# A change to a kernel

A Trainium2 kernel in Tile for eight cores. Each change is traced through the code before it is run; then its result is given, and at the end why.

## The kernel

This version passes the check below.

~~~python
import numpy as np
import concourse.bass as bass
import concourse.tile as tile
from concourse import mybir
BF = mybir.dt.bfloat16
F32 = mybir.dt.float32
U32 = mybir.dt.uint32
I32 = mybir.dt.int32
F16 = mybir.dt.float16
ACT = mybir.ActivationFunctionType
ALU = mybir.AluOpType
AX = mybir.AxisListType
NE = 24
def input_shard_spec():
    return {"L0_attn_x": (("core_a", "core_b", "hbm"), None, None)}
def _tables():
    import ml_dtypes
    bf = ml_dtypes.bfloat16
    p = np.arange(128)
    ident = np.eye(128, dtype=np.float32)
    bones = (p[:, None] // 8 == p[None, :] // 8).astype(np.float32)
    sel = np.zeros((128, 128), np.float32)
    sel[p % 32 == 0, :] = 1.0
    mask = np.stack([((p // 8) % 4 == j) for j in range(4)], 1).astype(np.float32)
    pos = np.arange(256, dtype=np.float32)[:, None]
    ids = np.arange(64, dtype=np.float32)
    theta = (np.float32(10000.0) ** (-2.0 * ids) / 64).astype(np.float32)
    r = (pos * theta[None]).astype(np.float32)
    order = np.concatenate([np.arange(0, 256, 2), np.arange(1, 256, 2)])
    cos, sin = np.cos(r).T[:, order], np.sin(r).T[:, order]
    cs = np.zeros((128, 2, 256), np.float32)
    cs[0::2, 0] = cos
    cs[1::2, 0] = cos
    cs[0::2, 1] = -sin
    cs[1::2, 1] = sin
    iota = np.tile(np.arange(NE, dtype=np.float32)[None], (128, 1))
    half = np.stack([(p < 64), (p >= 64)], 1).astype(np.float32)
    f32c = np.concatenate([mask, iota, half], 1).astype(np.float32)
    lt = (p[:, None] < p[None, :]).astype(np.float32)
    ones = np.ones((128, 128), np.float32)
    le = np.where(p[:, None] < NE, np.tile(p[:, None].astype(np.float32), (1, 128)), 0.0)
    i64 = np.tile(np.arange(1, 65, dtype=np.float32)[None], (128, 1))
    i256 = np.tile(np.arange(1, 257, dtype=np.float32)[None], (128, 1))
    i8 = np.tile(np.arange(8, dtype=np.float32)[None], (128, 1))
    rr = np.zeros((128, 4, 12, 4), np.float32)
    rr[:, :, :, 0] = p[:, None, None]
    rr[:, :, :, 1] = 128.0 * np.arange(4)[None, :, None]
    bfa = ident.astype(bf)
    bfc = np.concatenate([bones, lt, ones, le, i64, i256, i8, rr.reshape(128, 192), sel], 1).astype(bf)
    i512 = np.tile(np.arange(512)[None], (128, 1)).astype(np.float16)
    return bfa, bfc, f32c, cs.astype(np.float16), i512
SAFE2 = (80.0 * 12.0) ** 2
NV = 8
def moe(nc, tc, cp, wp, d):
    I, lt, ones, le, i64, i256, i8c, half = (d[k] for k in ("I", "lt", "ones", "le", "i64", "i256", "i8c", "half"))
    Rt, cw, M12, Mk, gk, xn2, ident, i512, b1p, b2p, w1, w2, x1, mine = (d[k] for k in (
        "Rt", "cw", "M12", "Mk", "gk", "xn2", "ident", "i512", "b1p", "b2p", "w1", "w2", "x1", "mine"))
    V, T, S = nc.vector, nc.tensor, nc.scalar
    with tc.tile_pool(name="psX", bufs=2, space=bass.MemoryType.PSUM) as psX, \
            tc.tile_pool(name="psH", bufs=2, space=bass.MemoryType.PSUM) as psH, \
            tc.tile_pool(name="psY", bufs=1, space=bass.MemoryType.PSUM) as psY:
        prk = psX.tile([128, 4, NE], F32, tag="px", name="prk")
        for t in range(4):
            T.matmul(prk[:, t, :], lt, M12[:, t, 0:NE], start=True, stop=(t == 0))
            for u in range(t):
                T.matmul(prk[:, t, :], ones, M12[:, u, 0:NE], start=False, stop=(u == t - 1))
        pcn = psY.tile([128, 64], F32, tag="pi", name="pcn")
        for t in range(4):
            T.matmul(pcn[:, 0:1], M12[:, t, :], ones[:, 0:1], start=(t == 0), stop=(t == 3))
        rk1 = cp.tile([128, 4, NE], BF, name="rk1")
        V.scalar_tensor_tensor(rk1[:], prk[:], 1.0, M12[:, :, 0:NE], ALU.add, ALU.mult)
        nb = cp.tile([128, 2], F32, name="nb")
        V.tensor_scalar(nb[:, 0:1], pcn[:, 0:1], 1.0 / 32.0, -33.0 / 32.0 - 0.5 + 1.0 / 64.0, ALU.mult, ALU.add)
        V.tensor_scalar(nb[:, 0:1], nb[:, 0:1], 8388608.0, -8388608.0, ALU.add, ALU.add)
        V.tensor_scalar(nb[:, 0:1], nb[:, 0:1], 0.0, None, ALU.max)
        nbm = cp.tile([128, 1 + NE], BF, name="nbm")
        V.tensor_copy(nbm[:, 0:1], nb[:, 0:1])
        V.tensor_scalar(nbm[:, 1:], lt[:, 0:NE], nb[:, 0:1], None, ALU.mult)
        pst = psY.tile([128, 64], F32, tag="pi", name="pst")
        T.matmul(pst[:, 0:1], lt, nbm[:, 0:1], start=True, stop=True)
        T.matmul(pst[:, 1:1 + NE], ones, nbm[:, 1:], start=True, stop=True)
        T.matmul(pst[:, 32:33], ones, nbm[:, 0:1], start=True, stop=True)
        se = cp.tile([128, 2], F32, name="se")
        V.tensor_copy(se[:, 0:1], pst[:, 0:1])
        V.tensor_tensor(se[:, 1:2], pst[:, 0:1], nb[:, 0:1], ALU.add)
        ntot = cp.tile([128, 1], I32, name="ntot")
        V.tensor_scalar(ntot[:], pst[:, 32:33], float(-NV), 0.0, ALU.add, ALU.max)
        st63 = cp.tile([128, NE], F32, name="st63")
        V.tensor_scalar(st63[:], pst[:, 1:1 + NE], 32.0, -63.0, ALU.mult, ALU.add)
        Eb = cp.tile([128, NV], BF, name="Eb")
        Eb2 = cp.tile([128, NV], BF, name="Eb2")
        V.tensor_scalar(Eb2[:], i8c, se[:, 1:2], None, ALU.is_lt)
        V.scalar_tensor_tensor(Eb[:], i8c, se[:, 0:1], Eb2[:], ALU.is_ge, ALU.mult)
        pei = psY.tile([128, 64], F32, tag="pi", name="pei")
        T.matmul(pei[:, 0:NV], le, Eb[:], start=True, stop=True)
        eid = cp.tile([1, NV], I32, name="eid")
        V.tensor_copy(eid[:], pei[0:1, 0:NV])
        w1o = cp.tile([128, NV, 512], BF, name="w1o")
        w2o = cp.tile([128, NV, 4, 128], BF, name="w2o")
        for q in range(NV // 4):
            _, vals = nc.values_load_multi_w_load_instructions(eid[0:1, 4 * q:4 * q + 4], engines=[mybir.EngineType.SP], min_val=0, max_val=NE - 1,
                                                               skip_runtime_bounds_check_because="one-hot times iota of 24 is in 0..23")
            for k in range(4):
                nc.sync.dma_start(out=w1o[:, 4 * q + k, :], in_=I["w1"][bass.ds(vals[k], 1)].rearrange("o d f -> d (o f)"))
                nc.sync.dma_start(out=w2o[:, 4 * q + k], in_=I["w2"][bass.ds(vals[k], 1)].rearrange("o (p c) d -> p (o c) d", c=4))
        acc = psY.tile([128, 4, 128], F32, tag="acc", name="acc")
        tcw = psX.tile([128, 4, 128], BF, tag="px", name="tcw")
        for t in range(4):
            T.transpose(tcw[:, t, :], cw[:, t, :], ident)
        cwT = cp.tile([128, 4, 128], BF, name="cwT")
        V.tensor_copy(cwT[:], tcw[:])
        for t in range(4):
            T.matmul(acc[:, t, :], cwT[:, t, :], b2p[:], start=(t == 0), stop=True, skip_group_check=True)
        v1 = cp.tile([128, 4, NE], F32, name="v1")
        V.tensor_tensor(v1[:], prk[:], st63[:, None, :].to_broadcast([128, 4, NE]), ALU.add)
        V.scalar_tensor_tensor(v1[:], prk[:], 64.0, v1[:], ALU.is_ge, ALU.mult)
        pk = cp.tile([128, 8], F32, name="pk")
        v2 = cp.tile([128, 2, 4, NE], F32, name="v2")
        V.tensor_tensor(v2[:], Mk[:], v1[:, None].to_broadcast([128, 2, 4, NE]), ALU.mult)
        V.tensor_reduce(pk[:], v2[:].rearrange("p k t e -> p (k t) e"), AX.X, ALU.add)
        def ffn(nblk, bw, Ehot, w1f, w2f, xg, tokid, gate, base):
            per = nblk // 2
            hTs = []
            for G in range(2):
                ph = psH.tile([128, per, 4, bw], F32, tag="ph", name="ph")
                for c in range(4):
                    T.matmul(ph[:, :, c, :], b1p[:].rearrange("p (f c) -> p c f", c=4)[:, c, :], Ehot[:, G * per:(G + 1) * per, None].to_broadcast([128, per, bw]),
                             start=(c == 0), stop=True, skip_group_check=True)
                for i in range(per):
                    for c in range(4):
                        T.matmul(ph[:, i, c, :], w1f(G * per + i, c), xg[:, G * 128 + i * bw:G * 128 + (i + 1) * bw],
                                 start=False, stop=True, skip_group_check=True)
                hT = wp.tile([128, per, 4, bw], BF, tag="hT", name="hT", bufs=4)
                S.activation(hT[:], ph[:], ACT.Gelu)
                hTs.append(hT)
            py = psY.tile([128, 2, 128], F32, tag="py", name="py")
            for G in range(2):
                for i in range(per):
                    for c in range(4):
                        T.matmul(py[i * bw:(i + 1) * bw, G, :], hTs[G][:, i, c, :], w2f(G * per + i, c), start=(c == 0), stop=(c == 3),
                                 tile_position=(0, i * bw))
            yb = wp.tile([128, 2, 128], BF, tag="yb", name="yb")
            S.copy(yb[:], py[:])
            for G in range(2):
                C = wp.tile([128, 512], BF, tag="C", name="C", bufs=4)
                V.tensor_scalar(C[:], i512[:], tokid[:, G:G + 1], gate[:, G:G + 1], ALU.is_equal, ALU.mult)
                for t in range(4):
                    T.matmul(acc[:, t, :], C[:, t * 128:(t + 1) * 128], yb[:, G, :], start=False, stop=True, skip_group_check=True)
        w1v = w1[:].rearrange("p e (f c) -> p e c f", c=4)
        w1ov = w1o[:].rearrange("p e (f c) -> p e c f", c=4)
        for ch in range(6):
            Pm = wp.tile([128, 4, 4, 64], BF, tag="Pm", name="Pm", bufs=3)
            for t in range(4):
                V.tensor_tensor(Pm[:, t], i64[:, None, :].to_broadcast([128, 4, 64]), rk1[:, t, 4 * ch:4 * ch + 4, None].to_broadcast([128, 4, 64]), ALU.is_equal)
            px = psX.tile([128, 256], F32, tag="px", name="px")
            pi = psY.tile([128, 64], F32, tag="pi", name="pi")
            Pf = Pm[:].rearrange("p t e r -> p t (e r)")
            for t in range(4):
                T.matmul(px[:], xn2[:, t, :], Pf[:, t, :], start=(t == 0), stop=(t == 3))
            for G in range(2):
                for t in range(4):
                    T.matmul(pi[:, 4 * G:4 * G + 4], Pf[:, t, G * 128:(G + 1) * 128], Rt[:, t, 2 * ch + G, :], start=(t == 0), stop=(t == 3))
            xg = wp.tile([128, 256], BF, tag="xg", name="xg")
            V.tensor_copy(xg[:], px[:])
            inf = wp.tile([128, 2, 4], F32, tag="inf", name="inf")
            V.tensor_copy(inf[:], pi[:, 0:8].rearrange("p (g c) -> p g c", g=2))
            tg = wp.tile([128, 2, 2], F32, tag="tg", name="tg")
            V.tensor_tensor(tg[:, 0, :], inf[:, :, 0], inf[:, :, 1], ALU.add)
            V.tensor_scalar(tg[:, 1, :], inf[:, :, 2], half[:, 0:1], None, ALU.mult)
            V.scalar_tensor_tensor(tg[:, 1, :], inf[:, :, 3], half[:, 1:2], tg[:, 1, :], ALU.mult, ALU.add)
            ffn(4, 64, ident[:, 4 * ch:4 * ch + 4], lambda i, c: w1v[:, 4 * ch + i, c, :], lambda i, c: w2[:, 4 * ch + i, c, :], xg, tg[:, 0], tg[:, 1], 256 * ch)
        Po = wp.tile([128, 8, 256], BF, tag="Po", name="Po")
        for q in range(8):
            V.tensor_scalar(Po[:, q, :], i256, pk[:, q:q + 1], None, ALU.is_equal)
        Ro = cp.tile([128, 8, 4], BF, name="Ro")
        nc.gpsimd.tensor_copy(Ro[:, :, 0:2], Rt[:, :, 0, 0:2][:, None].to_broadcast([128, 2, 4, 2]))
        nc.gpsimd.tensor_copy(Ro[:, :, 2], gk[:].rearrange("p k t -> p (k t)"))
        px = psX.tile([128, 256], F32, tag="px", name="px")
        pi = psY.tile([128, 64], F32, tag="pi", name="pi")
        for q in range(8):
            T.matmul(px[:], xn2[:, q % 4, :], Po[:, q, :], start=(q == 0), stop=(q == 7))
        for G in range(2):
            for q in range(8):
                T.matmul(pi[:, 4 * G:4 * G + 3], Po[:, q, G * 128:(G + 1) * 128], Ro[:, q, 0:3], start=(q == 0), stop=(q == 7))
        xg = wp.tile([128, 256], BF, tag="xg", name="xg")
        V.tensor_copy(xg[:], px[:])
        tg = wp.tile([128, 2, 2], F32, tag="tg", name="tg")
        inf = wp.tile([128, 2, 4], F32, tag="inf", name="inf")
        V.tensor_copy(inf[:, :, 0:3], pi[:, 0:8].rearrange("p (g c) -> p g c", g=2)[:, :, 0:3])
        V.tensor_tensor(tg[:, 0, :], inf[:, :, 0], inf[:, :, 1], ALU.add)
        V.tensor_copy(tg[:, 1, :], inf[:, :, 2])
        ffn(NV, 32, Eb[:], lambda i, c: w1ov[:, i, c, :], lambda i, c: w2o[:, i, c, :], xg, tg[:, 0], tg[:, 1], 1536)
        V.tensor_tensor(mine[:], x1[:], acc[:], ALU.add)
def kernel(tc, ins, outs):
    nc = tc.nc
    I = {k.replace("L0_attn_", "").replace("L0_ffn_", ""): v for k, v in ins.items()}
    bfa_np, bfc_np, f32c_np, cs_np, i512_np = _tables()
    bfa_d = nc.inline_tensor(bfa_np, name="bfa")
    bfc_d = nc.inline_tensor(bfc_np, name="bfc")
    f32c_d = nc.inline_tensor(f32c_np, name="f32c")
    cs_d = nc.inline_tensor(cs_np, name="cs")
    i512_d = nc.inline_tensor(i512_np, name="i512")
    V, T, S, G = nc.vector, nc.tensor, nc.scalar, nc.gpsimd
    from contextlib import ExitStack
    with ExitStack() as st:
        cp = st.enter_context(tc.tile_pool(name="const", bufs=1))
        wp = st.enter_context(tc.tile_pool(name="work", bufs=2))
        def row(v):
            return v.rearrange("(o d) -> o d", o=1)
        WP = cp.tile([128, 3, 128], BF, name="WP")
        WC = cp.tile([128, 3, 128], BF, name="WC")
        wd = cp.tile([128, 128], BF, name="wd")
        BG = cp.tile([128, 128 + NE], BF, name="BG")
        b1p = cp.tile([128, 512], BF, name="b1p")
        b2p = cp.tile([128, 128], BF, name="b2p")
        nh = cp.tile([128, 4], F32, name="nh")
        M12 = cp.tile([128, 4, 128], BF, name="M12")
        cw = cp.tile([128, 4, 128], BF, name="cw")
        vaug = cp.tile([128, 4, 16, 9], BF, name="vaug")
        V.memset(WP[:, 2, :], 0.0)
        V.memset(nh[:, 0:2], -0.5)
        V.memset(nh[:, 2:4], float(np.e))
        V.memset(WP[64:128, 0, :], 0.0)
        V.memset(WC[:], 0.0)
        V.memset(BG[:], 0.0)
        V.memset(vaug[:], 1.0)
        for t_ in (M12, cw, b1p, b2p):
            V.memset(t_[:], 0.0)
        x_sb = cp.tile([128, 2, 2, 128], BF, name="x_sb")
        ident_t = cp.tile([128, 128], BF, name="ident_sb")
        cs = cp.tile([128, 2, 256], F16, name="cs_sb")
        f32c = cp.tile([128, 6 + NE], F32, name="f32c_sb")
        bfc = cp.tile([128, bfc_np.shape[1]], BF, name="bfc_sb")
        wo = cp.tile([128, 128], BF, name="wo")
        gw = cp.tile([128, NE], BF, name="gw")
        i512 = cp.tile([128, 512], F16, name="i512_sb")
        w1 = cp.tile([128, NE, 512], BF, name="w1")
        w2 = cp.tile([128, NE, 4, 128], BF, name="w2")
        SP = nc.sync
        SP.dma_start(out=x_sb[:, 0], in_=I["x"][0].rearrange("(p q) d -> p q d", q=2))
        S.dma_start(out=ident_t[:], in_=bfa_d[:, :])
        SP.dma_start(out=wd[:, 0:64], in_=I["Wd_q_w"][:, :])
        S.dma_start(out=wd[:, 64:128], in_=I["Wd_kv_w"][:, :])
        def brow(r, c0, c1, n):
            G.dma_start(out=WP[r:r + 1, 2, c0:c1], in_=row(I[n]))
        brow(0, 0, 64, "Wd_q_b")
        brow(0, 64, 128, "Wd_kv_b")
        SP.dma_start(out=WP[:, 1, :], in_=I["Wk_r_w"][:, :])
        S.dma_start(out=WP[0:64, 0, :], in_=I["Wq_r_w"][:, :])
        brow(4, 0, 128, "Wk_r_b")
        brow(2, 0, 128, "Wq_r_b")
        SP.dma_start(out=cs[:], in_=cs_d[:, :, :])
        S.dma_start(out=WC[0:64, 0, :], in_=I["Wu_q_w"][:, :])
        brow(3, 0, 128, "Wu_k_b")
        SP.dma_start(out=WC[64:128, 1, :], in_=I["Wu_k_w"][:, :])
        SP.dma_start(out=f32c[:], in_=f32c_d[:, :])
        SP.dma_start(out=x_sb[:, 1], in_=I["x"][1].rearrange("(p q) d -> p q d", q=2))
        SP.dma_start(out=WC[64:128, 2, :], in_=I["Wu_v_w"][:, :])
        SP.dma_start(out=bfc[:], in_=bfc_d[:, :])
        SP.dma_start(out=wo[:], in_=I["Wo_w"][:, :])
        SP.dma_start(out=gw[:], in_=I["gate_w"][:, :])
        SP.dma_start(out=b1p[0:NE, :], in_=I["b1"][:, :])
        SP.dma_start(out=b2p[0:NE, :], in_=I["b2"][:, :])
        SP.dma_start(out=i512[:], in_=i512_d[:, :])
        for q in range(6):
            e0 = q * 4
            SP.dma_start(out=w1[:, e0:e0 + 4, :], in_=I["w1"][e0:e0 + 4].rearrange("e d f -> d e f"))
            SP.dma_start(out=w2[:, e0:e0 + 4], in_=I["w2"][e0:e0 + 4].rearrange("e (p c) d -> p e c d", c=4))
        ident = ident_t[:]
        bones, lt, ones, le, i64, i256, i8c = (bfc[:, x:y] for x, y in ((0, 128), (128, 256), (256, 384), (384, 512), (512, 576), (576, 832), (832, 840)))
        rr = bfc[:, 840:1032].rearrange("p (t g c) -> p t g c", t=4, g=12)
        sel = bfc[:, 1032:1160]
        mask = f32c[:, 0:4]
        iota = f32c[:, 4:4 + NE]
        half = f32c[:, 4 + NE:6 + NE]
        Rt = cp.tile([128, 4, 12, 4], BF, name="Rt")
        Mk = cp.tile([128, 2, 4, NE], BF, name="Mk")
        gk = cp.tile([128, 2, 4], BF, name="gk")
        xn2 = cp.tile([128, 4, 128], BF, name="xn2")
        x1 = cp.tile([128, 4, 128], F32, name="x1")
        wsw = cp.tile([128, 3, 128], BF, name="wsw")
        s2 = WP[:].rearrange("p w (i two) -> p w i two", two=2)
        d2 = wsw[:].rearrange("p w (i two) -> p w i two", two=2)
        QT = cp.tile([128, 2, 256], BF, name="QT")
        KT = cp.tile([128, 2, 256], BF, name="KT")
        QM = cp.tile([128, 2, 4, 256], BF, name="QM")
        xn = cp.tile([128, 2, 2, 128], BF, name="xn")
        xnT = cp.tile([128, 2, 256], BF, name="xnT")
        ctT = cp.tile([128, 2, 256], BF, name="ctT")
        t12 = cp.tile([128, 2, 2, 2, 256], BF, name="t12")
        at = cp.tile([128, 2, 2, 4, 4, 8], BF, name="at")
        bnd = cp.tile([128, 2], F32, name="bnd")
        dummy = cp.tile([128, 1], F32, name="dummy")
        mv = cp.tile([128, 2, 2, 2], F32, name="mv")
        ve = cp.tile([128, 2, 2], F32, name="ve")
        vaug5 = vaug[:].rearrange("p t (g j) c -> p t g j c", j=4)
        D = bass.ds
        def ln_stats(src, w):
            for t in range(2):
                bs = wp.tile([128, 6], F32, tag="bs", name="bs", bufs=4)
                V.bn_stats(bs[:], src(t))
                V.bn_aggr(mv[:, w, t, :], bs[:])
            V.tensor_scalar(ve[:, w, :], mv[:, w, :, 1], 1e-5, None, ALU.add)
        def ln_apply(src, dst, w):
            rs = wp.tile([128, 2], F32, tag="rs", name="rs", bufs=4)
            G.tensor_tensor(rs[:], ve[:, w, :], nh[:, 0:2], ALU.pow)
            for t in range(2):
                V.tensor_scalar(dst(t), src(t), mv[:, w, t, 0:1], rs[:, t:t + 1], ALU.subtract, ALU.mult)
        ENG = mybir.EngineType
        with tc.tile_pool(name="psM", bufs=1, space=bass.MemoryType.PSUM) as psM, \
                tc.tile_pool(name="psO", bufs=1, space=bass.MemoryType.PSUM) as psO, \
                tc.tile_pool(name="psT", bufs=3, space=bass.MemoryType.PSUM) as psT:
            def m_tile(shape, dt, name):
                return psM.tile(shape, dt, tag="m", name=name)
            def bias(out, i, k, start):
                T.matmul(out, (WP, wsw)[k][:, 2, :], ident[:, i:i + 1].to_broadcast([128, 256]), start=start, stop=True, skip_group_check=True)
            def acc_mm(out, l, r, start=False):
                T.matmul(out, l, r, start=start, stop=True, skip_group_check=True)
            def evac(b, out, in_):
                if b == 0:
                    S.copy(out, in_)
                else:
                    V.tensor_copy(out, in_)
            fr = {}
            def F_tp(b):
                tp = m_tile([128, 2, 128], BF, "tp") if b else fr["tp0"]
                for t in range(2):
                    T.transpose(tp[:, t, :], xn[:, b, t, :], ident)
                V.tensor_copy(xnT[:, b], tp[:].rearrange("p a b -> p (a b)"))
            def F_ct(b, pct):
                bias(pct, 0, 0, True)
                acc_mm(pct, wd[:], xnT[:, b])
                evac(b, ctT[:, b], pct)
            def F_rk(b, prk):
                bias(prk[:, 0, :], 4, 0, True)
                bias(prk[:, 1, :], 4, 1, False)
                acc_mm(prk[:, 0, :], WP[:, 1, :], xnT[:, b])
                acc_mm(prk[:, 1, :], wsw[:, 1, :], xnT[:, b])
                V.tensor_tensor(t12[:, b, 1], prk, cs[:], ALU.mult)
            def F_rq(b, prq):
                bias(prq[:, 0, :], 2, 0, True)
                bias(prq[:, 1, :], 2, 1, False)
                acc_mm(prq[:, 0, :], WP[:, 0, :], ctT[:, b])
                acc_mm(prq[:, 1, :], wsw[:, 0, :], ctT[:, b])
                V.tensor_tensor(t12[:, b, 0], prq, cs[:], ALU.mult)
            def F_pc(b, pc):
                bias(pc[:, 1, :], 3, 0, True)
                acc_mm(pc[:, 1, :], WC[:, 1, :], ctT[:, b])
                bias(pc[:, 0, :], 1, 0, False)
                acc_mm(pc[:, 0, :], WC[:, 0, :], ctT[:, b])
                for s in range(2):
                    acc_mm(pc[:, 1, :], ident, t12[:, b, 1, s, :])
                for s in range(2):
                    acc_mm(pc[:, 0, :], ident, t12[:, b, 0, s, :])
                if b == 0:
                    V.tensor_scalar(QM[:, b, 0, :], pc[:, 0, :], mask[:, 0:1], None, ALU.mult)
                evac(b, KT[:, b], pc[:, 1, :])
                evac(b, QT[:, b], pc[:, 0, :])
                for j in range(1 if b == 0 else 0, 4):
                    V.tensor_scalar(QM[:, b, j, :], QT[:, b], mask[:, j:j + 1], None, ALU.mult)
            def F_v(b):
                pv = m_tile([128, 2, 128], F32, "pv")
                for t in range(2):
                    acc_mm(pv[:, t, :], ident[:, 5:6].to_broadcast([128, 128]), WP[:, 2, :], start=(t == 0))
                    acc_mm(pv[:, t, :], ctT[:, b, t * 128:(t + 1) * 128], WC[:, 2, :])
                V.tensor_copy(vaug[:, 2 * b:2 * b + 2, :, 0:8], pv[:].rearrange("p t (h d) -> p t h d", d=8))
            def bound(b):
                sq = wp.tile([128, 2, 256], BF, tag="sq", name="sq")
                G.tensor_tensor(sq[:, 0, :], QT[:, b], QT[:, b], ALU.mult)
                G.tensor_tensor(sq[:, 1, :], KT[:, b], KT[:, b], ALU.mult)
                pb = m_tile([128, 2, 256], F32, "pb")
                acc_mm(pb[:].rearrange("p a b -> p (a b)"), bones, sq[:].rearrange("p a b -> p (a b)"), start=True)
                mm = wp.tile([128, 2], F32, tag="mm", name="mm")
                V.tensor_reduce(mm[:], pb[:], AX.X, ALU.max)
                V.tensor_tensor(bnd[:, b:b + 1], mm[:, 0:1], mm[:, 1:2], ALU.mult)
            def st_mms(kt, qm, psts, nm=None):
                if nm is not None:
                    for g in range(4):
                        r = slice(32 * g, 32 * g + 32)
                        T.matmul(psts[g // 2][:, g % 2, :, :], sel[r, :], nm[r, None, :].to_broadcast([32, 2, 256]), start=True, stop=True, tile_position=(32 * g, 0))
                for kc in range(2):
                    for g in range(4):
                        r = slice(32 * g, 32 * g + 32)
                        T.matmul(psts[g // 2][:, g % 2, kc, :], kt[r, kc * 128:(kc + 1) * 128], qm[r, :], start=(nm is None and kc == 0), stop=True,
                                 tile_position=(32 * g, 0), skip_group_check=True)
            def st_tiles():
                return [psT.tile([128, 2, 2, 256], F32, tag="st", name="pst") for _ in range(2)]
            def exp_of(pst):
                pT = wp.tile([128, 2, 2, 256], BF, tag="pT", name="pT", bufs=4)
                S.activation(pT[:], pst[:], ACT.Exp, scale=1.0 / 12.0)
                return pT
            def pv_mms(pT, outs_, vs):
                for gi in range(2):
                    for qt in range(2):
                        for kc in range(2):
                            T.matmul(outs_(gi, qt), pT[:, gi, kc, qt * 128:(qt + 1) * 128], vs(gi, kc), start=(kc == 0), stop=(kc == 1))
            def norm(b, po):
                rec = wp.tile([128, 2, 16], F32, tag="rec", name="rec")
                V.reciprocal(rec[:], po[:, :, :, 8])
                V.tensor_tensor(at[:, b].rearrange("p q g j c -> p q (g j) c"), po[:, :, :, 0:8], rec[:, :, :, None].to_broadcast([128, 2, 16, 8]), ALU.mult)
            def T_o(b):
                ta = m_tile([128, 2, 128], BF, "ta")
                for qt in range(2):
                    T.transpose(ta[:, qt, :], at[:, D(b, 1), qt].rearrange("p o g j c -> p (o g j c)"), ident)
                aT = wp.tile([128, 2, 128], BF, tag="aT", name="aT")
                V.tensor_copy(aT[:], ta[:])
                return aT
            def T_w(b, aT):
                pw = m_tile([128, 2, 128], F32, "pw")
                for qt in range(2):
                    acc_mm(pw[:, qt, :], ident[:, 0:1].to_broadcast([128, 128]), BG[:, 0:128], start=(qt == 0))
                for qt in range(2):
                    acc_mm(pw[:, qt, :], aT[:, qt, :], wo[:])
                V.tensor_tensor(x1[:, D(2 * b, 2), :], pw[:], x_sb[:, D(b, 1)].rearrange("p o q d -> p (o q) d"), ALU.add)
                ln_stats(lambda t: x1[:, D(2 * b + t, 1), :].rearrange("p o d -> p (o d)"), 1)
            def T_n(b):
                ln_apply(lambda t: x1[:, D(2 * b + t, 1), :].rearrange("p o d -> p (o d)"), lambda t: xn2[:, D(2 * b + t, 1), :].rearrange("p o d -> p (o d)"), 1)
            def T_t(b):
                t2 = m_tile([128, 2, 128], BF, "t2")
                for t in range(2):
                    T.transpose(t2[:, t, :], xn2[:, D(2 * b + t, 1), :].rearrange("p o d -> p (o d)"), ident)
                xn2T = wp.tile([128, 2, 128], BF, tag="xn2T", name="xn2T")
                V.tensor_copy(xn2T[:], t2[:])
                return xn2T
            def T_g(b, xn2T):
                sl = D(2 * b, 2)
                pg = m_tile([128, 2, NE], F32, "pg")
                for t in range(2):
                    acc_mm(pg[:, t, :], ident[:, 0:1].to_broadcast([128, 128]), BG[:, 128:128 + NE], start=(t == 0))
                for t in range(2):
                    acc_mm(pg[:, t, :], xn2T[:, t, :], gw[:])
                m8 = wp.tile([128, 2, 8], F32, tag="m8", name="m8")
                i8 = wp.tile([128, 2, 8], U32, tag="i8", name="i8")
                sc = wp.tile([128, 2, NE], F32, tag="sc", name="sc")
                V.tensor_copy(sc[:], pg[:])
                for t in range(2):
                    V.max(m8[:, t, :], sc[:, t, :])
                dd = wp.tile([128, 2], F32, tag="dd", name="dd")
                V.tensor_tensor(dd[:], m8[:, :, 1], m8[:, :, 0], ALU.subtract)
                e2 = wp.tile([128, 2], F32, tag="e2", name="e2")
                G.tensor_tensor(e2[:], nh[:, 2:4], dd[:], ALU.pow)
                for t in range(2):
                    V.max_index(i8[:, t, :], m8[:, t, :], sc[:, t, :])
                i8f = wp.tile([128, 2, 2], F32, tag="i8f", name="i8f")
                V.tensor_copy(i8f[:].rearrange("p k t -> p t k"), i8[:, :, 0:2])
                for k in range(2):
                    V.tensor_tensor(Mk[:, k, sl, :], iota[:, None, :].to_broadcast([128, 2, NE]), i8f[:, k, :, None].to_broadcast([128, 2, NE]), ALU.is_equal)
                V.tensor_tensor(M12[:, sl, 0:NE], Mk[:, 0, sl, :], Mk[:, 1, sl, :], ALU.add)
                gt = wp.tile([128, 2, 2], F32, tag="gt", name="gt")
                V.tensor_scalar(gt[:, 0, :], e2[:], 1.0, None, ALU.add)
                V.reciprocal(gt[:, 0, :], gt[:, 0, :])
                V.tensor_tensor(gt[:, 1, :], gt[:, 0, :], e2[:], ALU.mult)
                V.tensor_copy(gk[:, :, sl], gt[:])
                cw2 = wp.tile([128, 2, 2, NE], BF, tag="cw2", name="cw2")
                V.tensor_tensor(cw2[:], Mk[:, :, sl, :], gk[:, :, sl, None].to_broadcast([128, 2, 2, NE]), ALU.mult)
                V.tensor_tensor(cw[:, sl, 0:NE], cw2[:, 0], cw2[:, 1], ALU.add)
                V.tensor_copy(Rt[:, sl, :, 2:4], cw[:, sl, 0:NE].rearrange("p t (g c) -> p t g c", c=2))
            with tc.manual_schedule(engines={ENG.PE, ENG.DVE, ENG.Activation, ENG.Pool}):
                S.activation(dummy[:], nh[:, 0:1], ACT.Exp)
                for w in range(2):
                    S.copy(d2[:, :, :, w], s2[:, :, :, 1 - w])
                ln_stats(lambda t: x_sb[:, 0, t, :], 0)
                ln_apply(lambda t: x_sb[:, 0, t, :], lambda t: xn[:, 0, t, :], 0)
                brow(1, 0, 128, "Wu_q_b")
                brow(5, 0, 128, "Wu_v_b")
                G.dma_start(out=BG[0:1, 0:128], in_=row(I["Wo_b"]))
                G.dma_start(out=BG[0:1, 128:128 + NE], in_=row(I["gate_b"]))
                pr0, pr1 = st_tiles()
                fr["tp0"] = m_tile([128, 2, 128], BF, "tp")
                F_tp(0)
                F_ct(0, pr1[:, 1, 0, :])
                F_rk(0, pr0[:, 0])
                F_rq(0, pr0[:, 1])
                F_pc(0, pr1[:, 0])
                ln_stats(lambda t: x_sb[:, 1, t, :], 0)
                ln_apply(lambda t: x_sb[:, 1, t, :], lambda t: xn[:, 1, t, :], 0)
                G.tensor_copy(Rt[:], rr)
                tiles, pTs, pos = {}, {}, {}
                def scores(p):
                    tiles[p] = st_tiles()
                    st_mms(KT[:, p // 4], QM[:, p // 4, p % 4], tiles[p])
                def pvs(p, gp):
                    b, j = p // 4, p % 4
                    if j == 0 and gp == 0:
                        pos[b] = psO.tile([128, 2, 16, 9], F32, tag="po", name="po")
                    pv_mms(pTs[p, gp], lambda gi, qt: pos[b][:, qt, 4 * (2 * gp + gi) + j, :], lambda gi, kc: vaug[:, 2 * b + kc, 4 * (2 * gp + gi) + j, :])
                scores(0)
                F_v(0)
                hold = {}
                def misc_tile():
                    return m_tile([128, 2, 256], F32, "pf")
                fill = {(0, 0): lambda: F_tp(1), (0, 1): lambda: F_ct(1, misc_tile()[:, 0]), (1, 0): lambda: F_rk(1, misc_tile()[:]), (1, 1): lambda: F_rq(1, misc_tile()[:]),
                        (2, 0): lambda: F_pc(1, misc_tile()[:]), (2, 1): lambda: F_v(1), (3, 1): lambda: bound(0),
                        (5, 0): lambda: hold.update(aT=T_o(0)), (5, 1): lambda: (T_w(0, hold["aT"]), T_n(0)), (6, 1): lambda: hold.update(xT=T_t(0)),
                        (7, 0): lambda: T_g(0, hold["xT"]), (4, 1): lambda: bound(1)}
                for p in range(8):
                    pTs[p, 0] = exp_of(tiles[p][0])
                    if p < 7:
                        scores(p + 1)
                    if (p, 0) in fill:
                        fill[p, 0]()
                    if p:
                        pvs(p - 1, 1)
                    if p == 4:
                        norm(0, pos[0])
                    pvs(p, 0)
                    pTs[p, 1] = exp_of(tiles[p][1])
                    if (p, 1) in fill:
                        fill[p, 1]()
                    if p == 5:
                        over = wp.tile([128, 2], BF, tag="over", name="over")
                        V.tensor_scalar(over[:], bnd[:], SAFE2, None, ALU.is_lt)
                        pf = m_tile([128, 2], F32, "pf")
                        acc_mm(pf[:], ones, over[:], start=True)
                        flag = cp.tile([1, 1], I32, name="flag")
                        fs = wp.tile([1, 1], F32, tag="fs", name="fs")
                        V.tensor_reduce(fs[:], pf[0:1, :], AX.X, ALU.add)
                        V.tensor_scalar(flag[:], fs[:], -1.0, 256.0, ALU.mult, ALU.add)
                pvs(7, 1)
                S.activation(dummy[:], nh[:, 0:1], ACT.Gelu)
                norm(1, pos[1])
                T_w(1, T_o(1))
            _, (unsafe,) = nc.values_load_multi_w_load_instructions(flag[0:1, 0:1], min_val=0, max_val=256, skip_runtime_bounds_check_because="a count of at most 256")
            with tc.If(unsafe > 0, preferred_fallthrough_block=False):
                with tc.For_i(0, 2) as b:
                    with tc.For_i(0, 4) as j:
                        qs = wp.tile([128, 256], BF, tag="qs", name="qs")
                        V.tensor_copy(qs[:], QM[:, D(b, 1), D(j, 1), :].rearrange("p a b c -> p (a b c)"))
                        ks = wp.tile([128, 256], BF, tag="ks", name="ks")
                        V.tensor_copy(ks[:], KT[:, D(b, 1), :].rearrange("p a c -> p (a c)"))
                        vs = wp.tile([128, 2, 4, 9], BF, tag="vs", name="vs")
                        V.tensor_copy(vs[:], vaug5[:, D(2 * b, 2), :, D(j, 1), :].rearrange("p t g o c -> p t g (o c)"))
                        mw = wp.tile([128, 2, 128], BF, tag="mw", name="mw")
                        V.memset(mw[:], 0.0)
                        for gp in range(2):
                            ps = psT.tile([128, 2, 2, 256], F32, tag="st", name="ps")
                            for qt in range(2):
                                for gi in range(2):
                                    g = 2 * gp + gi
                                    r = slice(32 * g, 32 * g + 32)
                                    T.matmul(ps[:, gi, qt, :], qs[r, qt * 128:(qt + 1) * 128], ks[r, :], start=True, stop=True, tile_position=(32 * g, 0))
                            V.tensor_reduce(mw[:].rearrange("p q (g c) -> p g q c", g=4)[:, 2 * gp:2 * gp + 2, :, 0], ps[:], AX.X, ALU.max, negate=True)
                        tm = m_tile([128, 2, 128], BF, "tm")
                        for qt in range(2):
                            T.transpose(tm[:, qt, :], mw[:, qt, :], ident)
                        nm = wp.tile([128, 256], BF, tag="nm", name="nm")
                        V.tensor_copy(nm[:], tm[:].rearrange("p a b -> p (a b)"))
                        psts = st_tiles()
                        st_mms(ks, qs, psts, nm)
                        po = psO.tile([128, 2, 4, 9], F32, tag="po", name="po")
                        for gp in range(2):
                            pv_mms(exp_of(psts[gp]), lambda gi, qt: po[:, qt, 2 * gp + gi, :], lambda gi, kc: vs[:, kc, 2 * gp + gi, :])
                        rec = wp.tile([128, 2, 4], F32, tag="recx", name="rec")
                        V.reciprocal(rec[:], po[:, :, :, 8])
                        V.tensor_tensor(at[:, D(b, 1), :, :, D(j, 1), :].rearrange("p o q g j c -> p (o q) g (j c)"), po[:, :, :, 0:8],
                                        rec[:, :, :, None].to_broadcast([128, 2, 4, 8]), ALU.mult)
                    T_w(b, T_o(b))
                    T_n(b)
                    T_g(b, T_t(b))
            T_n(1)
            T_g(1, T_t(1))
        mine = cp.tile([128, 4, 128], BF, name="mine")
        moe(nc, tc, cp, wp, dict(I=I, cw=cw, lt=lt, ones=ones, le=le, i64=i64, i256=i256, i8c=i8c, half=half, Rt=Rt, M12=M12, Mk=Mk, gk=gk, xn2=xn2,
                                 ident=ident, i512=i512, b1p=b1p, b2p=b2p, w1=w1, w2=w2, x1=x1, mine=mine))
        every = cp.tile([128, 8, 512], BF, name="every")
        with tc.collective(replica_groups=[list(range(8))], shared_outs=[every[:]], sems=1) as cc:
            (recv,) = cc.sems
            cc.remote_dma_broadcast_einops(every[:], mine[:].rearrange("p t d -> p (t d)"), remote_sem=recv, repeat="R p f -> S p R f")
            cc.wait_inc(recv, 16, acquire=[every[:]])
        oT = outs[0][:, :, :].rearrange("b (p q) d -> p b (q d)", q=2)
        for q in range(4):
            (nc.sync, nc.scalar)[q % 2].dma_start(out=oT[:, 4 * q:4 * q + 4], in_=every[:, 2 * q:2 * q + 2, :].rearrange("p r (b f) -> p (r b) f", b=2))
~~~

## The check

Each version is built for the chip and then run in the instruction-level simulator with its race detector on. The run must end, and the outputs must be finite and agree with the reference within bounds. A version can fail by a data race, a semaphore race, a deadlock, NaN or inf, wrong values, a read of memory that it has not written, or a refusal by the build. The simulator fills memory that was never written with NaN and refuses most reads of bytes that still belong to an earlier tile. Tile gives a tile its slot at its first write; tiles of one tag take their slots in the order in which the code first writes them, while other ready work may be reordered; a deadlock over slots is found when the kernel is built.

## Change 1, to the kernel above

~~~diff
--- before.py
+++ after.py
@@ -49,6 +49,7 @@
     bfc = np.concatenate([bones, lt, ones, le, i64, i256, i8, rr.reshape(128, 192), sel], 1).astype(bf)
     i512 = np.tile(np.arange(512)[None], (128, 1)).astype(np.float16)
     return bfa, bfc, f32c, cs.astype(np.float16), i512
+NWARM = 9
 SAFE2 = (80.0 * 12.0) ** 2
 NV = 8
 def moe(nc, tc, cp, wp, d):
@@ -207,8 +208,9 @@
         wp = st.enter_context(tc.tile_pool(name="work", bufs=2))
         def row(v):
             return v.rearrange("(o d) -> o d", o=1)
-        WP = cp.tile([128, 3, 128], BF, name="WP")
+        WP = cp.tile([128, 4, 128], BF, name="WP")
         WC = cp.tile([128, 3, 128], BF, name="WC")
+        BR = cp.tile([128, 4, 128], BF, name="BR")
         wd = cp.tile([128, 128], BF, name="wd")
         BG = cp.tile([128, 128 + NE], BF, name="BG")
         b1p = cp.tile([128, 512], BF, name="b1p")
@@ -217,14 +219,14 @@
         M12 = cp.tile([128, 4, 128], BF, name="M12")
         cw = cp.tile([128, 4, 128], BF, name="cw")
         vaug = cp.tile([128, 4, 16, 9], BF, name="vaug")
-        V.memset(WP[:, 2, :], 0.0)
+        V.memset(BR[:], 0.0)
+        V.memset(WP[:, 2:4, :], 0.0)
         V.memset(nh[:, 0:2], -0.5)
         V.memset(nh[:, 2:4], float(np.e))
         V.memset(WP[64:128, 0, :], 0.0)
         V.memset(WC[:], 0.0)
         V.memset(BG[:], 0.0)
-        V.memset(vaug[:], 1.0)
-        for t_ in (M12, cw, b1p, b2p):
+        for t_ in (M12, cw, b2p, b1p):
             V.memset(t_[:], 0.0)
         x_sb = cp.tile([128, 2, 2, 128], BF, name="x_sb")
         ident_t = cp.tile([128, 128], BF, name="ident_sb")
@@ -237,25 +239,24 @@
         w1 = cp.tile([128, NE, 512], BF, name="w1")
         w2 = cp.tile([128, NE, 4, 128], BF, name="w2")
         SP = nc.sync
+        def brow(q, out, n):
+            q.dma_start(out=out, in_=row(I[n]))
         SP.dma_start(out=x_sb[:, 0], in_=I["x"][0].rearrange("(p q) d -> p q d", q=2))
         S.dma_start(out=ident_t[:], in_=bfa_d[:, :])
         SP.dma_start(out=wd[:, 0:64], in_=I["Wd_q_w"][:, :])
         S.dma_start(out=wd[:, 64:128], in_=I["Wd_kv_w"][:, :])
-        def brow(r, c0, c1, n):
-            G.dma_start(out=WP[r:r + 1, 2, c0:c1], in_=row(I[n]))
-        brow(0, 0, 64, "Wd_q_b")
-        brow(0, 64, 128, "Wd_kv_b")
+        brow(G, WP[0:1, 3, :], "Wk_r_b")
+        brow(G, WP[0:1, 2, :], "Wq_r_b")
         SP.dma_start(out=WP[:, 1, :], in_=I["Wk_r_w"][:, :])
         S.dma_start(out=WP[0:64, 0, :], in_=I["Wq_r_w"][:, :])
-        brow(4, 0, 128, "Wk_r_b")
-        brow(2, 0, 128, "Wq_r_b")
+        brow(SP, BR[0:1, 0, 0:64], "Wd_q_b")
+        brow(S, BR[0:1, 0, 64:128], "Wd_kv_b")
         SP.dma_start(out=cs[:], in_=cs_d[:, :, :])
         S.dma_start(out=WC[0:64, 0, :], in_=I["Wu_q_w"][:, :])
-        brow(3, 0, 128, "Wu_k_b")
         SP.dma_start(out=WC[64:128, 1, :], in_=I["Wu_k_w"][:, :])
         SP.dma_start(out=f32c[:], in_=f32c_d[:, :])
+        SP.dma_start(out=WC[64:128, 2, :], in_=I["Wu_v_w"][:, :])
         SP.dma_start(out=x_sb[:, 1], in_=I["x"][1].rearrange("(p q) d -> p q d", q=2))
-        SP.dma_start(out=WC[64:128, 2, :], in_=I["Wu_v_w"][:, :])
         SP.dma_start(out=bfc[:], in_=bfc_d[:, :])
         SP.dma_start(out=wo[:], in_=I["Wo_w"][:, :])
         SP.dma_start(out=gw[:], in_=I["gate_w"][:, :])
@@ -278,7 +279,8 @@
         gk = cp.tile([128, 2, 4], BF, name="gk")
         xn2 = cp.tile([128, 4, 128], BF, name="xn2")
         x1 = cp.tile([128, 4, 128], F32, name="x1")
-        wsw = cp.tile([128, 3, 128], BF, name="wsw")
+        wsw = cp.tile([128, 4, 128], BF, name="wsw")
+        bc = cp.tile([128, 8], F32, name="bc")
         s2 = WP[:].rearrange("p w (i two) -> p w i two", two=2)
         d2 = wsw[:].rearrange("p w (i two) -> p w i two", two=2)
         QT = cp.tile([128, 2, 256], BF, name="QT")
@@ -312,57 +314,51 @@
                 tc.tile_pool(name="psT", bufs=3, space=bass.MemoryType.PSUM) as psT:
             def m_tile(shape, dt, name):
                 return psM.tile(shape, dt, tag="m", name=name)
-            def bias(out, i, k, start):
-                T.matmul(out, (WP, wsw)[k][:, 2, :], ident[:, i:i + 1].to_broadcast([128, 256]), start=start, stop=True, skip_group_check=True)
             def acc_mm(out, l, r, start=False):
                 T.matmul(out, l, r, start=start, stop=True, skip_group_check=True)
-            def evac(b, out, in_):
+            def evac(b, out, in_, c):
                 if b == 0:
-                    S.copy(out, in_)
+                    S.activation(out, in_, ACT.Identity, bias=bc[:, c:c + 1])
                 else:
-                    V.tensor_copy(out, in_)
+                    V.tensor_scalar(out, in_, bc[:, c:c + 1], None, ALU.add)
             fr = {}
             def F_tp(b):
-                tp = m_tile([128, 2, 128], BF, "tp") if b else fr["tp0"]
+                tp = m_tile([128, 2, 128], BF, "tp")
                 for t in range(2):
                     T.transpose(tp[:, t, :], xn[:, b, t, :], ident)
                 V.tensor_copy(xnT[:, b], tp[:].rearrange("p a b -> p (a b)"))
             def F_ct(b, pct):
-                bias(pct, 0, 0, True)
-                acc_mm(pct, wd[:], xnT[:, b])
-                evac(b, ctT[:, b], pct)
+                acc_mm(pct, wd[:], xnT[:, b], start=True)
+                evac(b, ctT[:, b], pct, 0)
+            def rope(b, w, pr):
+                for s in range(2):
+                    V.scalar_tensor_tensor(t12[:, b, w, s, :], pr[:, s, :], bc[:, 2 + 3 * w + s:3 + 3 * w + s], cs[:, s, :], ALU.add, ALU.mult)
             def F_rk(b, prk):
-                bias(prk[:, 0, :], 4, 0, True)
-                bias(prk[:, 1, :], 4, 1, False)
-                acc_mm(prk[:, 0, :], WP[:, 1, :], xnT[:, b])
+                acc_mm(prk[:, 0, :], WP[:, 1, :], xnT[:, b], start=True)
                 acc_mm(prk[:, 1, :], wsw[:, 1, :], xnT[:, b])
-                V.tensor_tensor(t12[:, b, 1], prk, cs[:], ALU.mult)
+                rope(b, 1, prk)
             def F_rq(b, prq):
-                bias(prq[:, 0, :], 2, 0, True)
-                bias(prq[:, 1, :], 2, 1, False)
-                acc_mm(prq[:, 0, :], WP[:, 0, :], ctT[:, b])
+                acc_mm(prq[:, 0, :], WP[:, 0, :], ctT[:, b], start=True)
                 acc_mm(prq[:, 1, :], wsw[:, 0, :], ctT[:, b])
-                V.tensor_tensor(t12[:, b, 0], prq, cs[:], ALU.mult)
-            def F_pc(b, pc):
-                bias(pc[:, 1, :], 3, 0, True)
-                acc_mm(pc[:, 1, :], WC[:, 1, :], ctT[:, b])
-                bias(pc[:, 0, :], 1, 0, False)
+                rope(b, 0, prq)
+            def F_pk(b, pc):
+                acc_mm(pc[:, 1, :], WC[:, 1, :], ctT[:, b], start=True)
                 acc_mm(pc[:, 0, :], WC[:, 0, :], ctT[:, b])
                 for s in range(2):
                     acc_mm(pc[:, 1, :], ident, t12[:, b, 1, s, :])
+            def F_pq(b, pc):
                 for s in range(2):
                     acc_mm(pc[:, 0, :], ident, t12[:, b, 0, s, :])
                 if b == 0:
-                    V.tensor_scalar(QM[:, b, 0, :], pc[:, 0, :], mask[:, 0:1], None, ALU.mult)
-                evac(b, KT[:, b], pc[:, 1, :])
-                evac(b, QT[:, b], pc[:, 0, :])
+                    V.tensor_scalar(QM[:, b, 0, :], pc[:, 0, :], bc[:, 1:2], mask[:, 0:1], ALU.add, ALU.mult)
+                evac(b, KT[:, b], pc[:, 1, :], 4)
+                evac(b, QT[:, b], pc[:, 0, :], 1)
                 for j in range(1 if b == 0 else 0, 4):
                     V.tensor_scalar(QM[:, b, j, :], QT[:, b], mask[:, j:j + 1], None, ALU.mult)
             def F_v(b):
                 pv = m_tile([128, 2, 128], F32, "pv")
                 for t in range(2):
-                    acc_mm(pv[:, t, :], ident[:, 5:6].to_broadcast([128, 128]), WP[:, 2, :], start=(t == 0))
-                    acc_mm(pv[:, t, :], ctT[:, b, t * 128:(t + 1) * 128], WC[:, 2, :])
+                    acc_mm(pv[:, t, :], ctT[:, b, t * 128:(t + 1) * 128], WC[:, 2, :], start=(t == 0))
                 V.tensor_copy(vaug[:, 2 * b:2 * b + 2, :, 0:8], pv[:].rearrange("p t (h d) -> p t h d", d=8))
             def bound(b):
                 sq = wp.tile([128, 2, 256], BF, tag="sq", name="sq")
@@ -403,7 +399,7 @@
                 for qt in range(2):
                     T.transpose(ta[:, qt, :], at[:, D(b, 1), qt].rearrange("p o g j c -> p (o g j c)"), ident)
                 aT = wp.tile([128, 2, 128], BF, tag="aT", name="aT")
-                V.tensor_copy(aT[:], ta[:])
+                V.tensor_scalar(aT[:], ta[:], bc[:, 7:8], None, ALU.add)
                 return aT
             def T_w(b, aT):
                 pw = m_tile([128, 2, 128], F32, "pw")
@@ -459,22 +455,35 @@
                 S.activation(dummy[:], nh[:, 0:1], ACT.Exp)
                 for w in range(2):
                     S.copy(d2[:, :, :, w], s2[:, :, :, 1 - w])
+                pr0, pr1 = st_tiles()
+                for _ in range(NWARM):
+                    acc_mm(pr0[:, 0].rearrange("p a b -> p (a b)"), M12[:, 0, :], M12[:].rearrange("p a b -> p (a b)"), start=True)
                 ln_stats(lambda t: x_sb[:, 0, t, :], 0)
                 ln_apply(lambda t: x_sb[:, 0, t, :], lambda t: xn[:, 0, t, :], 0)
-                brow(1, 0, 128, "Wu_q_b")
-                brow(5, 0, 128, "Wu_v_b")
-                G.dma_start(out=BG[0:1, 0:128], in_=row(I["Wo_b"]))
-                G.dma_start(out=BG[0:1, 128:128 + NE], in_=row(I["gate_b"]))
-                pr0, pr1 = st_tiles()
-                fr["tp0"] = m_tile([128, 2, 128], BF, "tp")
+                brow(G, BR[0:1, 2, :], "Wu_k_b")
+                brow(G, BR[0:1, 1, :], "Wu_q_b")
                 F_tp(0)
+                pb_ = pr1[:, 1, 1, :]
+                for c, (src, k) in enumerate(((BR, 0), (BR, 1), (WP, 2), (wsw, 2), (BR, 2), (WP, 3), (wsw, 3), (BR, 3))):
+                    if c in (0, 2, 3, 5, 6):
+                        acc_mm(pb_[:, c:c + 1], src[:, k, :], ident[:, 0:1], start=True)
+                V.tensor_copy(bc[:, 0:1], pb_[:, 0:1])
                 F_ct(0, pr1[:, 1, 0, :])
+                V.tensor_copy(bc[:, 2:4], pb_[:, 2:4])
+                V.tensor_copy(bc[:, 5:7], pb_[:, 5:7])
                 F_rk(0, pr0[:, 0])
                 F_rq(0, pr0[:, 1])
-                F_pc(0, pr1[:, 0])
-                ln_stats(lambda t: x_sb[:, 1, t, :], 0)
-                ln_apply(lambda t: x_sb[:, 1, t, :], lambda t: xn[:, 1, t, :], 0)
+                F_pk(0, pr1[:, 0])
+                for c, k in ((1, 1), (4, 2)):
+                    acc_mm(pb_[:, 8 + c:9 + c], BR[:, k, :], ident[:, 0:1], start=True)
+                V.tensor_copy(bc[:, 1:2], pb_[:, 9:10])
+                V.tensor_copy(bc[:, 4:5], pb_[:, 12:13])
+                F_pq(0, pr1[:, 0])
+                brow(G, BR[0:1, 3, :], "Wu_v_b")
+                V.memset(vaug[:], 1.0)
                 G.tensor_copy(Rt[:], rr)
+                brow(G, BG[0:1, 0:128], "Wo_b")
+                brow(G, BG[0:1, 128:128 + NE], "gate_b")
                 tiles, pTs, pos = {}, {}, {}
                 def scores(p):
                     tiles[p] = st_tiles()
@@ -486,15 +495,33 @@
                     pv_mms(pTs[p, gp], lambda gi, qt: pos[b][:, qt, 4 * (2 * gp + gi) + j, :], lambda gi, kc: vaug[:, 2 * b + kc, 4 * (2 * gp + gi) + j, :])
                 scores(0)
                 F_v(0)
+                ln_stats(lambda t: x_sb[:, 1, t, :], 0)
+                ln_apply(lambda t: x_sb[:, 1, t, :], lambda t: xn[:, 1, t, :], 0)
                 hold = {}
                 def misc_tile():
-                    return m_tile([128, 2, 256], F32, "pf")
-                fill = {(0, 0): lambda: F_tp(1), (0, 1): lambda: F_ct(1, misc_tile()[:, 0]), (1, 0): lambda: F_rk(1, misc_tile()[:]), (1, 1): lambda: F_rq(1, misc_tile()[:]),
-                        (2, 0): lambda: F_pc(1, misc_tile()[:]), (2, 1): lambda: F_v(1), (3, 1): lambda: bound(0),
-                        (5, 0): lambda: hold.update(aT=T_o(0)), (5, 1): lambda: (T_w(0, hold["aT"]), T_n(0)), (6, 1): lambda: hold.update(xT=T_t(0)),
-                        (7, 0): lambda: T_g(0, hold["xT"]), (4, 1): lambda: bound(1)}
+                    hold["m"] = m_tile([128, 2, 256], F32, "pf")
+                    return hold["m"]
+                def verdict():
+                    over = wp.tile([128, 2], BF, tag="over", name="over")
+                    V.tensor_scalar(over[:], bnd[:], SAFE2, None, ALU.is_lt)
+                    pf = m_tile([128, 2], F32, "pf")
+                    acc_mm(pf[:], ones, over[:], start=True)
+                    fs = wp.tile([1, 1], F32, tag="fs", name="fs")
+                    V.tensor_reduce(fs[:], pf[0:1, :], AX.X, ALU.add)
+                    V.tensor_scalar(flag[:], fs[:], -1.0, 256.0, ALU.mult, ALU.add)
+                def bv_col():
+                    pbv = m_tile([128, 1], F32, "pbv")
+                    acc_mm(pbv[:], BR[:, 3, :], ident[:, 0:1], start=True)
+                    V.tensor_copy(bc[:, 7:8], pbv[:])
+                flag = cp.tile([1, 1], I32, name="flag")
+                fill = {(0, 1): lambda: F_tp(1), (1, 0): lambda: F_ct(1, misc_tile()[:, 0]), (1, 1): lambda: F_rk(1, misc_tile()[:]), (2, 0): lambda: F_rq(1, misc_tile()[:]),
+                        (2, 1): lambda: F_pk(1, misc_tile()[:]), (3, -1): lambda: F_pq(1, hold["m"][:]), (3, 1): lambda: (F_v(1), bv_col()), (4, 0): lambda: bound(0),
+                        (4, 1): lambda: bound(1), (5, 0): lambda: verdict(), (5, 1): lambda: hold.update(aT=T_o(0)), (6, 0): lambda: (T_w(0, hold["aT"]), T_n(0)),
+                        (7, 0): lambda: hold.update(xT=T_t(0)), (7, 1): lambda: T_g(0, hold["xT"])}
                 for p in range(8):
                     pTs[p, 0] = exp_of(tiles[p][0])
+                    if (p, -1) in fill:
+                        fill[p, -1]()
                     if p < 7:
                         scores(p + 1)
                     if (p, 0) in fill:
@@ -507,15 +534,6 @@
                     pTs[p, 1] = exp_of(tiles[p][1])
                     if (p, 1) in fill:
                         fill[p, 1]()
-                    if p == 5:
-                        over = wp.tile([128, 2], BF, tag="over", name="over")
-                        V.tensor_scalar(over[:], bnd[:], SAFE2, None, ALU.is_lt)
-                        pf = m_tile([128, 2], F32, "pf")
-                        acc_mm(pf[:], ones, over[:], start=True)
-                        flag = cp.tile([1, 1], I32, name="flag")
-                        fs = wp.tile([1, 1], F32, tag="fs", name="fs")
-                        V.tensor_reduce(fs[:], pf[0:1, :], AX.X, ALU.add)
-                        V.tensor_scalar(flag[:], fs[:], -1.0, 256.0, ALU.mult, ALU.add)
                 pvs(7, 1)
                 S.activation(dummy[:], nh[:, 0:1], ACT.Gelu)
                 norm(1, pos[1])
~~~

### Trace

1. The hunks in order.
- `NWARM = 9`: a constant.
- `WP` grows to [128, 4, 128]; new `BR` [128, 4, 128] BF.
- Memsets: `BR` whole, `WP[:, 2:4, :]`; the `vaug` memset moves away; `b1p`, `b2p` swap.
- Bias DMAs: `brow(q, out, n)`; q and kv biases to `BR` row 0 slice 0 over SP and S; rope biases to `WP[0:1, 2:4]`; `WC` slice 2 loads before `x_sb[:, 1]`.
- `wsw` grows to four slices; new `bc` [128, 8] F32.
- Front functions: bias matmuls go, `evac` takes a column, `rope` appears, `F_pc` splits into `F_pk` and `F_pq`, `F_v` loses its bias.
- `T_o` adds `bc[:, 7:8]`.
- Prologue: nine warm matmuls into `pr0[:, 0]`, columns through `pb_ = pr1[:, 1, 1, :]`, bias DMAs on Pool, `vaug` memset.
- Batch 1 LayerNorm after `F_v(0)`; the fill table changes, with a key (3, -1); `verdict` and `bv_col` are new; the old p == 5 block goes.

2. Do the columns hold the right biases? `acc_mm(pb_[:, c:c+1], src[:, k, :], ident[:, 0:1])` gives out[m] = src[0, k, m], since ident column 0 is one only at row 0. The order is c=0 BR0 (Wd q, kv), 1 BR1 (Wu_q), 2 WP2 (Wq_r), 3 wsw2, 4 BR2 (Wu_k), 5 WP3 (Wk_r), 6 wsw3, 7 BR3 (Wu_v). `rope` reads `bc[:, 2 + 3 * w + s:...]`: w=0 gives 2, 3 and w=1 gives 5, 6. `evac` uses 0 for ct, 4 for KT, 1 for QT. The late pair uses `pb_[:, 8 + c:9 + c]`, so columns 9 and 12, read back as `pb_[:, 9:10]` and `pb_[:, 12:13]`. All eight agree.

3. Are all rows of those stationary operands written? Rows 1 to 127 enter the contraction times zero, and NaN there would spread. `V.memset(BR[:], 0.0)` and `V.memset(WP[:, 2:4, :], 0.0)` cover them. The swap copies read all of `s2`: slice 0 is rows 0:64 by DMA and 64:128 by memset, slice 1 is a full DMA, 2 and 3 are memset plus row 0. So `wsw` has no unwritten byte.

4. Is the swapped bias right? `wsw[:, 2]` and `wsw[:, 3]` hold the bias with pairs exchanged, and `prk[:, 1]` comes from `wsw[:, 1]`, exchanged likewise. `(pr + bias) * cs` then equals the former matmul-accumulated form, up to rounding.

5. Do `start=True` writes in one bank destroy anything? `pr1[:, 1]` is 2 × 256 × 4 = 2048 bytes, one bank, shared by pct and `pb_`. The Trainium skill's PSUM page says `first_mm` clears bits over the bank and leaves data. Each column is a one-matmul group, so nothing accumulates after a clear. F_ct's start comes with columns 2, 3, 5, 6 still unread; their data survives and the later `V.tensor_copy(bc[:, 2:4], ...)` gets it. `pst` in `moe` has the same three-starts-then-read form, with the same rule behind it.

6. Do the accumulating groups keep their bits? F_rk: start on `prk[:, 0, :]` clears the bank, then `prk[:, 1, :]` without start finds clear bits and overwrites. F_pk: start on pc[:, 1], overwrite on pc[:, 0], then adds. Between F_pk(0) and F_pq(0) the late columns go to `pr1[:, 1]`, another bank than pc = `pr1[:, 0]`. For b=1 nothing touches the "m" bank between them (step 8). F_v starts at t == 0; t = 1 overwrites. The warm matmuls, 512 columns, end in one bank; F_rk's start replaces them. Their operand `M12` is memset to zero earlier.

7. Is the bank shared by two readers at once? ScalarE evacuates pct while VectorE copies `pb_[:, 2:4]`. Bank dependencies within `pr1` serialize different engines, and all accesses name that one tile. PE's late columns follow F_rq, which already needed `ctT`.

8. Slots of tag "m", one buffer, in code order: tp(0), pv(0); p=0: tp(1); p=1: ct, rk; p=2: rq, then F_pk(1) on `hold["m"]`. At p=3, `exp_of` runs, then `fill[3, -1]` calls `F_pq(1, hold["m"][:])`, and no `m_tile` comes in between. F_pq reads the tile that F_pk wrote. Then pv(1), pbv, pb, pb, verdict's pf, ta, pw, t2, pg. Each is consumed before the next is written, so no circular wait forms. Tag "st": pr0 is first written by the warm loop, pr1 by `pb_`, matching allocation order; scores(0) takes the third slot, then pr0's after rope has read it.

9. Does a consumer under the manual order precede its producer? scores(4) is issued at p=3 after fill (3, -1), which writes KT, QT, QM for b=1. pvs(4, 0) follows (3, 1), where F_v(1) fills `vaug[:, 2:4]`. The `vaug` memset stands before F_v(0) in DVE order, so it does not wipe values; column 8 stays one. `xn[:, 1]` is made before F_tp(1) at (0, 1). `bc[:, 7:8]` is written at (3, 1), `T_o(0)` reads at (5, 1), and norm(0) ran at p=4. verdict at (5, 0) follows both bounds; `flag` is still read after the block.

10. The late v bias: softmax rows are normalized by column 8, so sum p(v + b)/sum p = sum pv/sum p + b. In `T_o` the partitions of `ta` are (g j c), the head-by-8 order of Wu_v's columns, and bc column 7 indexes the same. The fallback loop also goes through `T_o(b)` and reads unbiased `vaug`, so it agrees.

11. Legality. `V.scalar_tensor_tensor` has one PSUM tensor, a pointer scalar and `cs` in SBUF. The QM form takes two F32 pointer scalars, `bc` and `mask`, of equal dtype as the VectorE page requires. Identity with a [128, 1] bias is a normal ACTIVATE. Would the biases on SP and S need a cast, which only Pool DMAs may do? The drawn dtype is not printed, but `b1`, `b2` and all weights go over SP into BF tiles without one. That leaves a small risk for `Wd_q_b` and `Wd_kv_b`.

12. Pool order: its pow for batch 0 precedes the two `brow(G, BR...)`; nothing that pow needs waits on them. BR3, BG and Rt are written before bv_col, T_w and T_g. SBUF growth is under 2 KiB.

13. No fault emerged. The riskiest access is the split accumulation in `hold["m"]` across (2, 1) and (3, -1), closed by `fill[p, -1]()` standing before `scores(p + 1)` with no `m_tile` between. The forecast is a pass, with the unseen bias dtype the main doubt.

Verdict before the run: it passes the check (chance of passing: 88 in 100).

### Result

The version passed the check.

## Why change 1 passed

A near version read memory that it had not written, or went out of bounds:

~~~text
concourse.bass_interp.WorkerFailure: Worker process crashed during simulation: 1 (exit code 1), 2 (exit code 1), 3 (exit code 1), 4 (exit code 1), 5 (exit code 1), 6 (exit code 1), 7 (exit code 1), 8 (exit code 1)
Worker 1 raised RuntimeError: Attempt to read data for sbuf tensor b1p_105 (id: 11) accessed memory that's partially uninitialized
(The other workers' errors are in this exception's `raised`, and on stderr.)
~~~

From that version to this one:

~~~diff
--- before.py
+++ after.py
@@ -227,5 +227,5 @@
         V.memset(WC[:], 0.0)
         V.memset(BG[:], 0.0)
-        for t_ in (M12, cw, b2p):
+        for t_ in (M12, cw, b2p, b1p):
             V.memset(t_[:], 0.0)
         x_sb = cp.tile([128, 2, 2, 128], BF, name="x_sb")
~~~

The check turns on `b1p`, a [128, 512] tile of which the only load, `SP.dma_start(out=b1p[0:NE, :], ...)`, fills rows 0 to 23. The bias matmul in `ffn` takes `b1p[:].rearrange("p (f c) -> p c f", c=4)[:, c, :]`, all 128 partitions, as its stationary operand. The moving operand `Ehot` (columns of `ident`, later `Eb`) is also 128 partitions tall. Rows 24 to 127 are multiplied by zeros, but they are still read, and NaN times zero would not vanish.

The changed tuple `for t_ in (M12, cw, b2p, b1p):` still clears the whole tile. It only exchanges the last two names of the earlier `(M12, cw, b1p, b2p)`, so the kernel before the change had the same protection.

The near version's loop was `(M12, cw, b2p)`. Its run ended with "Attempt to read data for sbuf tensor b1p_105 ... accessed memory that's partially uninitialized", which fits 24 written rows of 128. The message names the tile, not the instruction; the `ffn` bias matmul is the only instruction in the code that reads `b1p`.

The deciding rule is the check's refusal of never-written bytes, shown by the message, together with the operand's 128 rows in the code. The bytes such a read would find on a chip were not run.

The trace in hindsight. The forecast was right. One detail of step 11 is false: it says that all weights go over SP, but `Wd_kv_w`, `Wq_r_w` and `Wu_q_w` go over `S.dma_start`. Its point stands, since those loads also fill BF tiles from a queue other than Pool's. Steps 2, 6 and 8 decided the new work: column numbers, bank clears and the single "m" slot recount correctly. The risk the near version exposes was left untested: step 1 records that "`b1p`, `b2p` swap", and step 3 checks unwritten rows only for `BR`, `WP` and `wsw`, never counting `b1p`'s 24 loaded rows against the 128 that the bias matmul reads. Step 11 rested on an unprinted dtype; the pass settles that the builder accepted the SP and S bias loads.

To carry over. When a change edits a list of tiles to clear, compare the names before and after, and for each tile set the rows its DMA fills against the rows a matmul reads, including those multiplied by zero.
